# A change to a kernel

A Trainium2 kernel in Tile. Each change is traced through the code before it is run; then its result is given, and at the end why.

## The kernel

This version passes the check below.

~~~python
import math
from contextlib import ExitStack
import concourse.bass as bass
import concourse.tile as tile
from concourse import mybir
from concourse.masks import make_identity
from concourse._compat import with_exitstack
F32 = mybir.dt.float32
BF16 = mybir.dt.bfloat16
I32 = mybir.dt.int32
AF = mybir.ActivationFunctionType
ALU = mybir.AluOpType
AX = mybir.AxisListType
PSUM = bass.MemoryType.PSUM
EPS = 1e-5
Q = 127.0
MAGIC = 12582912.0
RSQRT_SEED = float(0x5F3759DF)
ENG = mybir.EngineType
ORDERED = (ENG.PE, ENG.DVE, ENG.Activation, ENG.SP)
LOG_EXP = "natural_log_exp_and_others"
@with_exitstack
def xattn_ffn_kernel(
    ctx: ExitStack,
    tc: tile.TileContext,
    x: bass.AP,
    cT: bass.AP,
    wq: bass.AP,
    wk: bass.AP,
    wv: bass.AP,
    wo: bass.AP,
    gq: bass.AP,
    gk: bass.AP,
    w1T: bass.AP,
    b1: bass.AP,
    w2T: bass.AP,
    b2: bass.AP,
    out: bass.AP,
):
    nc = tc.nc
    P = 128
    B, S, C = x.shape
    CC, SK = cT.shape[1:]
    INNER = wq.shape[1]
    D = gq.shape[0]
    F = w1T.shape[1]
    KC, KCC, KF = C // P, CC // P, F // P
    HG = 4
    NG = INNER // (HG * D)
    GW = HG * D
    NJ = 3
    SKP = NJ * P
    ROWS = [min(P, SK - j * P) for j in range(NJ)]
    BK = 32
    NB = P // BK
    HB = BK // 2
    NF = S // HB
    BP = 2
    NPAIR = B // BP
    TP = BP * S
    NW = 512
    PIECE = 2048
    NP = KC * F // PIECE
    block = nc.cur_bb.bb
    first = len(block.instructions)
    def in_written_order():
        last = {}
        edge = mybir.DependencyInfo(mybir.DependencyClass.NoSync, mybir.DependencyReason.DATA)
        for ins in list(block.instructions)[first:]:
            if ins.engine in ORDERED:
                if ins.engine in last:
                    tc.add_manual_dep(ins, last[ins.engine], edge, reason="order")
                last[ins.engine] = ins.name
    const = ctx.enter_context(tc.tile_pool(name="const", bufs=1))
    small = ctx.enter_context(tc.tile_pool(name="small", bufs=3))
    wpool = ctx.enter_context(tc.tile_pool(name="wpool", bufs=1))
    work = ctx.enter_context(tc.tile_pool(name="work", bufs=2))
    ffn = ctx.enter_context(tc.tile_pool(name="ffn", bufs=1))
    dram = ctx.enter_context(tc.tile_pool(name="dram", bufs=2, space=bass.MemoryType.DRAM))
    ps_mm = ctx.enter_context(tc.tile_pool(name="ps_mm", bufs=3, space=PSUM))
    ps_tr = ctx.enter_context(tc.tile_pool(name="ps_tr", bufs=1, space=PSUM))
    ps_sc = ctx.enter_context(tc.tile_pool(name="ps_sc", bufs=4, space=PSUM))
    def mm_tile(name):
        return ps_mm.tile([P, NW], F32, tag="mm", name=name)
    def tr_tile(name):
        return ps_tr.tile([P, NW], F32, tag="tr", name=name)
    def trh_tile(name, i):
        pool, tag = ((ps_tr, "tr"), (ps_mm, "mm"))[i % 2]
        return pool.tile([P, 2 * NW], BF16, tag=tag, name=name)
    nc.scalar.preload_act_table_set(LOG_EXP)
    ident = const.tile([P, P], F32, name="ident")
    make_identity(nc, ident)
    ident_h = const.tile([P, P], BF16, name="ident_h")
    nc.vector.tensor_copy(ident_h, ident)
    ones = const.tile([P, 1], F32, name="ones")
    nc.vector.memset(ones, 1.0)
    eps = const.tile([P, 1], F32, name="eps")
    nc.vector.memset(eps, EPS)
    eps_d = const.tile([P, 1], F32, name="eps_d")
    nc.vector.memset(eps_d, D * EPS)
    gq_sb = const.tile([D, 1], F32, name="gq_sb")
    gk_sb = const.tile([D, 1], F32, name="gk_sb")
    gqk = const.tile([D, 1], F32, name="gqk")
    w1q = const.tile([P, KC, F], BF16, name="w1q")
    w2q = const.tile([P, KF, C], BF16, name="w2q")
    absw1 = const.tile([P, 1], F32, name="absw1")
    absw2 = const.tile([P, 1], F32, name="absw2")
    b1_sb = const.tile([S, F], F32, name="b1_sb")
    b2_sb = const.tile([S, C], F32, name="b2_sb")
    def rsqrt(y, ss, rows, n, scale, eps_t):
        a = small.tile([P, 16], F32, tag="rs_a", name="rs_a")[:rows, :n]
        g = small.tile([P, 16], F32, tag="rs_g", name="rs_g")[:rows, :n]
        t = small.tile([P, 16], F32, tag="rs_t", name="rs_t")[:rows, :n]
        u = small.tile([P, 16], F32, tag="rs_u", name="rs_u")[:rows, :n]
        nc.scalar.activation(t, ss, AF.Ln, bias=eps_t[:rows], scale=scale)
        nc.vector.tensor_scalar(a, ss, scale, eps_t[:rows], ALU.mult, ALU.add)
        nc.scalar.activation(g, t, AF.Exp, scale=-0.5)
        nc.vector.tensor_tensor(u, g, g, ALU.mult)
        nc.vector.scalar_tensor_tensor(u, u, -0.5, a, ALU.mult, ALU.mult)
        nc.vector.scalar_tensor_tensor(y, u, 1.5, g, ALU.add, ALU.mult)
    def layernorm_stats(src, mv):
        st = small.tile([S, 6], F32, tag="bn", name="bn")
        nc.vector.bn_stats(out=st, in_=src)
        nc.vector.bn_aggr(out=mv, in_=st)
    def quant_scale(absmax, rows):
        s = small.tile([P, 1], F32, tag="qs", name="qs")[:rows]
        nc.vector.reciprocal(s, absmax)
        nc.vector.tensor_scalar(s, s, Q, None, ALU.mult)
        return s
    p_bufs = []
    for n in range(HG):
        p_bufs.append(const.tile([P, SKP], F32, name=f"probs_{n}"))
        nc.vector.memset(p_bufs[n], 0.0)
    def load_wq(g):
        wq_t = wpool.tile([P, KC, GW], F32, tag="wq", name=f"wq_{g}")
        nc.sync.dma_start(
            out=wq_t, in_=wq[:, bass.ts(g % NG, GW)].rearrange("(k p) n -> p k n", p=P)
        )
        return wq_t
    def load_wk(g):
        wk_t = wpool.tile([P, KCC, GW], F32, tag="wk", name=f"wk_{g}", bufs=2)
        nc.sync.dma_start(
            out=wk_t, in_=wk[:, bass.ts(g % NG, GW)].rearrange("(k p) n -> p k n", p=P)
        )
        return wk_t
    def load_wvo(g):
        cols = bass.ts(g % NG, GW)
        wv_t = wpool.tile([P, KCC, GW], F32, tag="wv", name=f"wv_{g}")
        wo_t = wpool.tile([P, HG, C], F32, tag="wo", name=f"wo_{g}")
        nc.sync.dma_start(out=wv_t, in_=wv[:, cols].rearrange("(k p) n -> p k n", p=P))
        nc.sync.dma_start(out=wo_t, in_=wo[cols, :].rearrange("(h p) c -> p h c", p=P))
        return wv_t, wo_t
    def load_ctx(b):
        t = work.tile([P, KCC, SKP], F32, tag="cT", name=f"cT_{b}", bufs=3)
        nc.vector.memset(t[:, :, SK:], 0.0)
        nc.sync.dma_start(out=t[:, :, :SK], in_=cT[b].rearrange("(k p) s -> p k s", p=P))
        return t
    def load_x(p, tag):
        t = work.tile([S, BP, C], F32, tag=tag, name=f"{tag}_{p}", bufs=1)
        nc.sync.dma_start(out=t, in_=x[p * BP : (p + 1) * BP].rearrange("b s c -> s b c"))
        return t
    def weight_piece(srcT, width, i, tag):
        st = ffn.tile([P, PIECE], F32, tag="hid", name=f"stage_{tag}_{i}")
        n_k = PIECE // width
        nc.sync.dma_start(
            out=st.rearrange("p (k n) -> p k n", n=width),
            in_=srcT[i * n_k * P : (i + 1) * n_k * P, :].rearrange("(k p) n -> p k n", p=P),
        )
        return st
    def weight_absmax(srcT, width, i, pm, absmax, tag):
        st = weight_piece(srcT, width, i, f"{tag}_max")
        yield
        nc.vector.tensor_reduce(pm[:, i : i + 1], st, AX.X, ALU.max, apply_absolute_value=True)
        if i == NP - 1:
            pm1 = small.tile([P, 1], F32, tag="pm1", name=f"pm1_{tag}")
            nc.vector.tensor_reduce(pm1, pm, AX.X, ALU.max)
            nc.gpsimd.partition_all_reduce(absmax, pm1, P, bass.bass_isa.ReduceOp.max)
    def weight_quantize(srcT, width, i, absmax, dst, tag):
        st = weight_piece(srcT, width, i, f"{tag}_q")
        yield
        nc.vector.tensor_scalar(st, st, quant_scale(absmax, P), MAGIC, ALU.mult, ALU.add)
        nc.vector.tensor_scalar(dst[:, bass.ts(i, PIECE)], st, MAGIC, Q, ALU.subtract, ALU.min)
    weight_jobs = []
    for srcT, width, absmax, dst, tag in (
        (w1T, F, absw1, w1q.rearrange("p k n -> p (k n)"), "w1"),
        (w2T, C, absw2, w2q.rearrange("p k n -> p (k n)"), "w2"),
    ):
        pm = const.tile([P, NP], F32, name=f"pm_{tag}")
        for i in range(NP):
            weight_jobs.append(lambda a=(srcT, width, i, pm, absmax, tag): weight_absmax(*a))
        for i in range(NP):
            weight_jobs.append(lambda a=(srcT, width, i, absmax, dst, tag): weight_quantize(*a))
    def normed_tokens(p, x_t):
        mv = small.tile([S, BP, 2], F32, tag="mv", name=f"mv_{p}")
        for i in range(BP):
            layernorm_stats(x_t[:, i, :], mv[:, i, :])
            yield
        rstd = small.tile([S, BP], F32, tag="rstd", name=f"rstd_{p}")
        rsqrt(rstd, mv[:, :, 1], S, BP, 1.0, eps)
        yield
        xns = []
        for i in range(BP):
            xn = x_t[:, i, :]
            nc.vector.tensor_scalar(xn, xn, mv[:, i, 0:1], rstd[:, i : i + 1], ALU.subtract, ALU.mult)
            xns.append(xn)
        yield xns
    def channels_first(p, i, xn, xnT):
        pt = tr_tile(f"pxn_{p}_{i}")
        for k in range(KC):
            nc.tensor.transpose(pt[:, k * S : (k + 1) * S], xn[:, k * P : (k + 1) * P], ident[:S, :S])
        nc.scalar.copy(
            xnT[:, :, i * S : (i + 1) * S], pt[:, : KC * S].rearrange("p (k s) -> p k s", s=S)
        )
    def context_rows(b, cT_t):
        c_t = work.tile([P, NJ, CC], F32, tag="c", name=f"c_{b}", bufs=3)
        for j0, j1 in ((0, 2), (2, 3)):
            pt = tr_tile(f"pc_{b}_{j0}")
            for j in range(j0, j1):
                for k in range(KCC):
                    nc.tensor.transpose(
                        pt[:, (j - j0) * CC + k * P : (j - j0) * CC + (k + 1) * P],
                        cT_t[:, k, j * P : (j + 1) * P], ident,
                    )
            nc.scalar.copy(
                c_t[:, j0:j1, :].rearrange("p j c -> p (j c)"), pt[:, : (j1 - j0) * CC]
            )
            yield c_t
    queried = {}
    def queries(G, wq_t, xnT, h0):
        if h0 == 0:
            queried[G] = [work.tile([D, HG, TP], F32, tag="qT", name=f"qT_{G}"), None, []]
        pq = mm_tile(f"pq_{G}_{h0}")
        for h in range(h0, h0 + 2):
            for k in range(KC):
                nc.tensor.matmul(
                    pq[:, (h - h0) * TP : (h - h0 + 1) * TP], wq_t[:, k, h * D : (h + 1) * D],
                    xnT[:, k, :], start=(k == 0), stop=(k == KC - 1),
                )
        sq = work.tile([D, 2, TP], F32, tag="qsq", name=f"qsq_{G}_{h0}")
        nc.scalar.activation(sq.rearrange("p h t -> p (h t)"), pq[:, : 2 * TP], AF.Square)
        queried[G][2].append(sq)
        yield
        nc.vector.tensor_scalar(
            queried[G][0][:, h0 : h0 + 2, :].rearrange("p h t -> p (h t)"), pq[:, : 2 * TP],
            gqk, None, ALU.mult,
        )
    def query_sums(G):
        pss = ps_sc.tile([P, NW], F32, tag="sc", name=f"pss_{G}")
        for h in range(HG):
            for i in range(BP):
                col = i * HG + h
                nc.tensor.matmul(
                    pss[:S, col : col + 1], queried[G][2][h // 2][:, h % 2, i * S : (i + 1) * S], ones,
                    start=True, stop=True,
                )
        yield
        rq = work.tile([S, BP * HG], F32, tag="rq", name=f"rq_{G}")
        rsqrt(rq, pss[:S, : BP * HG], S, BP * HG, 1.0, eps_d)
        queried[G][1] = rq
    def keys(u, cT_t, wk_t):
        kk = work.tile([P, NJ, GW], F32, tag="kk", name=f"kk_{u}")
        ss = small.tile([P, NJ, HG], F32, tag="kss", name=f"kss_{u}")
        for j in range(NJ):
            pk = mm_tile(f"pkk_{u}_{j}")
            for k in range(KCC):
                nc.tensor.matmul(
                    pk[:, :GW], cT_t[:, k, j * P : (j + 1) * P], wk_t[:, k, :],
                    start=(k == 0), stop=(k == KCC - 1),
                )
            nc.scalar.copy(kk[:, j, :], pk[:, :GW])
            sq = work.tile([P, GW], F32, tag="ksq", name=f"ksq_{u}_{j}")
            nc.scalar.activation(sq, pk[:, :GW], AF.Square)
            nc.vector.tensor_reduce(ss[:, j, :], sq.rearrange("p (h d) -> p h d", d=D), AX.X, ALU.add)
            yield
        rk = small.tile([P, NJ, HG], F32, tag="rk", name=f"rk_{u}")
        rsqrt(rk.rearrange("p j h -> p (j h)"), ss.rearrange("p j h -> p (j h)"), P, NJ * HG, 1.0 / D, eps)
        yield
        kz = work.tile([P, NB, NJ, HG, BK], F32, tag="kz", name=f"kz_{u}", bufs=1)
        for j in range(NJ):
            kv = kk[:, j, :].rearrange("p (h d) -> p h d", d=D)
            nc.vector.tensor_tensor(kv, kv, rk[:, j, :].unsqueeze(2).to_broadcast([P, HG, D]), ALU.mult)
            nc.vector.transpose(
                kz[:, :, j, :, :].rearrange("p a h r -> p h a r"),
                kk[:, j, :].rearrange("p (h a r) -> p h a r", h=HG, r=BK),
            )
            if j == NJ - 1:
                kd = dram.tile([NB, BK, NB, NJ * HG * BK], F32, tag="kd", name=f"kd_{u}")
                for i in range(NB):
                    nc.sync.dma_start(
                        out=kd[:, :, i, :].rearrange("a d n -> d a n"),
                        in_=kz[i * BK : (i + 1) * BK, :, :, :, :].rearrange("d a j h r -> d a (j h r)"),
                    )
                kds[u] = kd
            yield
    def fetch_keys(u, kd):
        kT = work.tile([D, NB, NJ, HG, BK], F32, tag="kT", name=f"kT_{u}")
        nc.sync.dma_start(
            out=kT.rearrange("p i j h r -> p (i j h r)"), in_=kd.rearrange("a d i n -> (a d) (i n)")
        )
        return kT
    def attention_probs(u, qT, rq, kT):
        i = u % BP
        sc, total = [], small.tile([S, HG], F32, tag="total", name=f"total_{u}")
        for h in range(HG):
            sc.append(ps_sc.tile([P, NW], F32, tag="sc", name=f"sc_{u}_{h}"))
            nc.tensor.matmul(
                sc[h][:S, : SKP].rearrange("p (j i r) -> p j i r", j=NJ, r=BK), qT[:, h, i * S : (i + 1) * S],
                kT[:, :, :, h, :].rearrange("p i j r -> p j i r"), start=True, stop=True,
            )
        for h0 in range(0, HG, 2):
            scale = rq[:, i * HG + h0 : i * HG + h0 + 2]
            top = small.tile([S, 2], F32, tag="top", name=f"top_{u}_{h0}")
            for h in range(2):
                nc.vector.tensor_reduce(top[:, h : h + 1], sc[h0 + h][:S, :SK], AX.X, ALU.max, negate=True)
            bias = small.tile([S, 2], F32, tag="bias", name=f"bias_{u}_{h0}")
            nc.vector.tensor_tensor(bias, top, scale, ALU.mult)
            for h in range(2):
                nc.scalar.activation(
                    p_bufs[h0 + h][:S, :SK], sc[h0 + h][:S, :SK], AF.Exp, bias=bias[:, h : h + 1],
                    scale=scale[:, h : h + 1], accum_out=total[:, h0 + h : h0 + h + 1],
                )
        yield
        inv = small.tile([S, HG], F32, tag="inv", name=f"inv_{u}")
        nc.vector.reciprocal(inv, total)
        yield
        for h in range(HG):
            nc.scalar.mul(p_bufs[h][:S, :SK], p_bufs[h][:S, :SK], inv[:, h : h + 1])
    def send_probs(u):
        pz = work.tile([P, NB, 2, NJ, HG, HB], F32, tag="pz", name=f"pz_{u}", bufs=1)
        for h in range(HG):
            nc.vector.transpose(
                pz[:, :, :, :, h, :].rearrange("p a f j q -> p j a f q"),
                p_bufs[h].rearrange("p (j a r) -> p j a r", j=NJ, r=BK),
            )
        pd = dram.tile([NB, BK, NF, NJ * HG * HB], F32, tag="pd", name=f"pd_{u}")
        for i in range(NB):
            n = min(2, NF - 2 * i)
            nc.sync.dma_start(
                out=pd[:, :, 2 * i : 2 * i + n, :].rearrange("a r f n -> r a (f n)"),
                in_=pz[i * BK : (i + 1) * BK, :, :n, :, :, :].rearrange("r a f j h q -> r a (f j h q)"),
            )
        return pd
    def probs_tile(u):
        return work.tile([P, NF, NJ, HG, HB], F32, tag="pT", name=f"pT_{u}")
    def fetch_probs(u, pd):
        pT = probs_tile(u)
        nc.sync.dma_start(
            out=pT.rearrange("p f j h q -> p (f j h q)"), in_=pd.rearrange("a r f n -> (a r) (f n)")
        )
        return pT
    def probs_T(u):
        pT = probs_tile(u)
        for h in range(HG):
            pp = mm_tile(f"pp_{u}_{h}")
            for j in range(NJ):
                nc.tensor.transpose(
                    pp[:, j * S : (j + 1) * S], p_bufs[h][:S, j * P : (j + 1) * P], ident[:S, :S]
                )
            dst = pT[:, :, :, h, :].rearrange("p f j q -> p j f q")
            src = pp[:, : NJ * S].rearrange("p (j f q) -> p j f q", j=NJ, q=HB)
            if h % 2:
                nc.vector.tensor_copy(dst, src)
            else:
                nc.scalar.copy(dst, src)
        return pT
    weighed = {}
    def weigh_context(u, c_t, pT, k):
        G, i = divmod(u, BP)
        if (i, k) == (0, 0):
            weighed[G] = work.tile([P, KCC, HG, BP, S], F32, tag="wc", name=f"wc_{G}", bufs=1)
        pu = mm_tile(f"pu_{u}_{k}")
        for j in range(NJ):
            nc.tensor.matmul(
                pu[:, : HG * S], c_t[: ROWS[j], j, k * P : (k + 1) * P],
                pT[: ROWS[j], :, j, :, :].rearrange("p f h q -> p f (h q)"),
                start=(j == 0), stop=(j == NJ - 1),
            )
        yield
        nc.scalar.copy(
            weighed[G][:, k, :, i, :].rearrange("p h (f q) -> p f h q", q=HB),
            pu[:, : HG * S].rearrange("p (f h q) -> p f h q", h=HG, q=HB),
        )
    oTs, aTs = {}, {}
    def values(G, wv_t, h0, i=None):
        if G not in oTs:
            oTs[G] = work.tile([D, HG, TP], F32, tag="oT", name=f"oT_{G}", bufs=1)
        wc = weighed[G]
        lo, n = (0, TP) if i is None else (i * S, S)
        step = NW // n
        po = mm_tile(f"po_{G}_{h0}_{lo}")
        for h in range(h0, h0 + step):
            for k in range(KCC):
                nc.tensor.matmul(
                    po[:, (h - h0) * n : (h - h0 + 1) * n], wv_t[:, k, h * D : (h + 1) * D],
                    wc[:, k, h, :, :].rearrange("p b s -> p (b s)")[:, lo : lo + n],
                    start=(k == 0), stop=(k == KCC - 1),
                )
        nc.scalar.copy(
            oTs[G][:, h0 : h0 + step, lo : lo + n],
            po[:, : step * n].rearrange("p (h t) -> p h t", t=n),
        )
    def project_out(G, wo_t, c0, i=None):
        p, g = divmod(G, NG)
        if p not in aTs:
            aTs[p] = work.tile([P, KC, TP], F32, tag="aT", name=f"aT_{p}", bufs=1)
        lo, n = (0, TP) if i is None else (i * S, S)
        step = NW // n
        pw = mm_tile(f"pw_{G}_{c0}_{lo}")
        for c in range(c0, c0 + step):
            for h in range(HG):
                nc.tensor.matmul(
                    pw[:, (c - c0) * n : (c - c0 + 1) * n], wo_t[:, h, c * P : (c + 1) * P],
                    oTs[G][:, h, lo : lo + n], start=(h == 0), stop=(h == HG - 1),
                )
        yield
        dst = aTs[p][:, c0 : c0 + step, lo : lo + n]
        src = pw[:, : step * n].rearrange("p (c t) -> p c t", t=n)
        if g == 0:
            nc.vector.tensor_copy(dst, src)
        else:
            nc.vector.tensor_tensor(dst, dst, src, ALU.add)
    def row_absmax(src, name):
        m = small.tile([S, 1], F32, tag="rowmax", name=name)
        nc.vector.tensor_reduce(m, src, AX.X, ALU.max, apply_absolute_value=True)
        return m
    def dequant_scale(m, absw, name):
        d = small.tile([S, 1], F32, tag="deq", name=name, bufs=4)
        nc.vector.tensor_scalar(d, m, absw[:S], 1.0 / (Q * Q), ALU.mult, ALU.mult)
        return d
    def quantize_rows(dst, t, absmax):
        nc.vector.tensor_scalar(t, t, quant_scale(absmax, S), MAGIC, ALU.mult, ALU.add)
        nc.vector.tensor_scalar(dst, t, MAGIC, Q, ALU.subtract, ALU.min)
    def transpose_rows(dst, src, k0, n, name, i=0):
        pt = trh_tile(f"{name}_{k0}", i)
        for k in range(k0, k0 + n):
            nc.tensor.transpose(
                pt[:, (k - k0) * S : (k - k0 + 1) * S], src[:, k * P : (k + 1) * P], ident_h[:S, :S]
            )
        nc.vector.tensor_copy(dst[:, k0 : k0 + n, :].rearrange("p k s -> p (k s)"), pt[:, : n * S])
    def residual(p, i, x2):
        pa = tr_tile(f"pa_{p}_{i}")
        for c in range(KC):
            nc.tensor.transpose(pa[:S, c * P : (c + 1) * P], aTs[p][:, c, i * S : (i + 1) * S], ident)
        nc.vector.tensor_tensor(x2[:, i, :], x2[:, i, :], pa[:S, :C], ALU.add)
    class FeedForward:
        def __init__(self, p, i, x2):
            self.p, self.i, self.x2 = p, i, x2[:, i, :]
            self.all_x2 = x2
            self.n = f"{p}_{i}"
        def add(self):
            residual(self.p, self.i, self.all_x2)
        def stats(self, mv, rstd):
            self.mv, self.rstd = mv, rstd
        def quantize_in(self):
            n = self.n
            xn = ffn.tile([S, C], F32, tag="y", name=f"xn2_{n}")
            nc.vector.tensor_scalar(xn, self.x2, self.mv[:, 0:1], self.rstd, ALU.subtract, ALU.mult)
            m = row_absmax(xn, f"m1_{n}")
            self.d1 = dequant_scale(m, absw1, f"d1_{n}")
            self.xq = ffn.tile([S, C], BF16, tag="xq", name=f"xq_{n}")
            quantize_rows(self.xq, xn, m)
        def turn_in(self, i=0):
            self.xqT = ffn.tile([P, KC, S], BF16, tag="xqT", name=f"xqT_{self.n}")
            transpose_rows(self.xqT, self.xq, 0, KC, f"pxq_{self.n}", i)
        def bias_out(self):
            nc.vector.tensor_tensor(self.x2, self.x2, b2_sb, ALU.add)
        def hidden(self, n):
            if n == 0:
                self.hid = ffn.tile([P, PIECE], F32, tag="hid", name=f"hid_{self.n}")[:S, :]
            cols = bass.ts(n, NW)
            ph = mm_tile(f"ph_{self.n}_{n}")
            for k in range(KC):
                nc.tensor.matmul(
                    ph[:S, :], self.xqT[:, k, :], w1q[:, k, cols], start=(k == 0), stop=(k == KC - 1)
                )
            yield
            nc.vector.scalar_tensor_tensor(
                self.hid[:, cols], ph[:S, :], self.d1, b1_sb[:, cols], ALU.mult, ALU.add
            )
        def gelu(self):
            nc.scalar.activation(self.hid, self.hid, AF.Gelu_apprx_tanh)
            nc.scalar.preload_act_table_set(LOG_EXP)
        def largest(self):
            self.m = row_absmax(self.hid, f"m2_{self.n}")
            self.d2 = dequant_scale(self.m, absw2, f"d2_{self.n}")
        def quantize_hidden(self):
            self.hq = ffn.tile([S, F], BF16, tag="hq", name=f"hq_{self.n}")
            quantize_rows(self.hq, self.hid, self.m)
            self.hqT = ffn.tile([P, KF, S], BF16, tag="hqT", name=f"hqT_{self.n}")
        def turn_hidden(self, half, i=0):
            transpose_rows(self.hqT, self.hq, half * KF // 2, KF // 2, f"phq_{self.n}", i)
        def output(self):
            py = mm_tile(f"py_{self.n}")
            for k in range(KF):
                nc.tensor.matmul(
                    py[:S, :C], self.hqT[:, k, :], w2q[:, k, :], start=(k == 0), stop=(k == KF - 1)
                )
            yield
            y = ffn.tile([S, C], F32, tag="y", name=f"y_{self.n}")
            nc.vector.scalar_tensor_tensor(y, py[:S, :C], self.d2, self.x2, ALU.mult, ALU.add)
            nc.sync.dma_start(out=out[self.p * BP + self.i], in_=y)
    def pair_stats(p, x2):
        mv = small.tile([S, BP, 2], F32, tag="mv2", name=f"mv2_{p}", bufs=2)
        rstd = small.tile([S, BP], F32, tag="rstd2", name=f"rstd2_{p}", bufs=2)
        for i in range(BP):
            layernorm_stats(x2[:, i, :], mv[:, i, :])
        rsqrt(rstd, mv[:, :, 1], S, BP, 1.0, eps)
        return [(mv[:, i, :], rstd[:, i : i + 1]) for i in range(BP)]
    NGG = NPAIR * NG
    NU = NGG * BP
    cTs, cs, kds, kTs, pTs, pds = {}, {}, {}, {}, {}, {}
    wqs, wks, wvos, xs, xnTs = {}, {}, {}, {}, {}
    def batch_of(u):
        return u // (NG * BP) * BP + u % BP
    def run(gen):
        for _ in gen:
            pass
    def make_keys(u):
        return keys(u, cTs[batch_of(u)], wks[u // BP]) if u < NU else iter(())
    jobs = iter(weight_jobs)
    staged = []
    def weight_job():
        if staged:
            run(staged.pop())
        job = next(jobs, None)
        if job is not None:
            staged.append(job())
            next(staged[0])
    wks[0] = load_wk(0)
    cTs[0] = load_ctx(0)
    xs[0] = load_x(0, "x1")
    cTs[1] = load_ctx(1)
    wqs[0] = load_wq(0)
    nc.sync.dma_start(out=gq_sb, in_=gq.rearrange("(d o) -> d o", o=1))
    nc.sync.dma_start(out=gk_sb, in_=gk.rearrange("(d o) -> d o", o=1))
    wks[1] = load_wk(1)
    xnTs[0] = work.tile([P, KC, TP], F32, tag="xnT", name="xnT_0")
    tok = normed_tokens(0, xs[0])
    k0, k1, k2 = make_keys(0), make_keys(1), make_keys(2)
    next(k0)
    next(k0)
    next(tok)
    next(k0)
    next(tok)
    next(k0)
    next(tok)
    xns = next(tok)
    next(k1)
    next(k0)
    next(k1)
    channels_first(0, 0, xns[0], xnTs[0])
    next(k0)
    next(k1)
    channels_first(0, 1, xns[1], xnTs[0])
    next(k0)
    next(k1)
    nc.vector.tensor_tensor(gqk, gq_sb, gk_sb, ALU.mult)
    next(k2)
    q0 = queries(0, wqs[0], xnTs[0], 0)
    q1 = queries(0, wqs[0], xnTs[0], 2)
    next(q0)
    next(k1)
    run(q0)
    next(k2)
    next(k1)
    next(k2)
    next(q1)
    kTs[0] = fetch_keys(0, kds.pop(0))
    next(k1)
    next(k2)
    run(q1)
    wqs[1] = load_wq(1)
    c0, c1 = context_rows(0, cTs[0]), context_rows(1, cTs[1])
    cs[0] = next(c0)
    ssum = query_sums(0)
    next(ssum)
    next(k2)
    run(ssum)
    run(c0)
    next(k2)
    cs[1] = next(c1)
    next(k2)
    kTs[1] = fetch_keys(1, kds.pop(1))
    run(c1)
    ff, x2 = [], None
    for u in range(NU):
        G, i = divmod(u, BP)
        p, g = divmod(G, NG)
        at = (g, i)
        end = u == NU - 1
        fed = bool(ff)
        at_probs = attention_probs(u, *queried[G][:2], kTs.pop(u))
        next(at_probs)
        if u > 0 and u + 1 < NU:
            kTs[u + 1] = fetch_keys(u + 1, kds.pop(u + 1))
        if u > 0:
            pTs[u - 1] = fetch_probs(u - 1, pds.pop(u - 1))
        pu = []
        if u > 1:
            pu = [weigh_context(u - 2, cs[batch_of(u - 2)], pTs[u - 2], k) for k in range(KCC)]
            next(pu[0])
        if fed:
            if at == (1, 1):
                ff[0].quantize_in()
            elif at == (2, 1):
                ff[0].quantize_hidden()
            elif at == (3, 0):
                ff[1].quantize_in()
            elif at == (3, 1):
                ff[1].largest()
                if p == NPAIR - 1:
                    ff[1].quantize_hidden()
        if p + 1 < NPAIR and at == (2, 0):
            tok = normed_tokens(p + 1, xs[p + 1])
            next(tok)
            next(tok)
            next(tok)
        next(at_probs)
        for w in pu[:1]:
            run(w)
        if p + 1 < NPAIR and at == (2, 1):
            xnTs[p + 1] = work.tile([P, KC, TP], F32, tag="xnT", name=f"xnT_{p + 1}")
            channels_first(p + 1, 0, xns[0], xnTs[p + 1])
        if at == (0, 1) and p > 0:
            crows = context_rows(p * BP + 1, cTs[p * BP + 1])
            next(crows)
        if at == (3, 1) and p + 1 < NPAIR:
            crows = context_rows(p * BP + 2, cTs[p * BP + 2])
            next(crows)
        for w in pu[1:]:
            next(w)
        run(at_probs)
        for w in pu[1:]:
            run(w)
        pTs.pop(u - 2, None)
        if not end:
            pds[u] = send_probs(u)
        if fed and at == (1, 1):
            ff[0].bias_out()
        if fed and at == (3, 0):
            ff[1].bias_out()
        if 2 <= u <= 10:
            weight_job()
        if u == 9:
            nc.sync.dma_start(out=b1_sb, in_=b1.partition_broadcast(S))
            nc.sync.dma_start(out=b2_sb, in_=b2.partition_broadcast(S))
        if i == 0 and G > 0:
            wvos[G - 1] = load_wvo(G - 1)
        if i == 0 and G + 2 < NGG:
            wks[G + 2] = load_wk(G + 2)
        if i == 1 and G + 2 < NGG:
            wqs[G + 2] = load_wq(G + 2)
        if p + 1 < NPAIR:
            if at == (1, 0):
                xs[p + 1] = load_x(p + 1, "x1")
                cTs[(p + 1) * BP] = load_ctx((p + 1) * BP)
            if at == (2, 0):
                cTs[(p + 1) * BP + 1] = load_ctx((p + 1) * BP + 1)
        kg = make_keys(u + 2) if u > 0 else iter(())
        turn = None
        if fed and at == (2, 1):
            turn = ff[0]
        if fed and at == (0, 0):
            turn = ff[1]
        next(kg, None)
        if p + 1 < NPAIR and at == (2, 1):
            channels_first(p + 1, 1, xns[1], xnTs[p + 1])
        if (at == (0, 1) and p > 0) or (at == (3, 1) and p + 1 < NPAIR):
            cs[p * BP + 1 + (g > 0)] = next(crows)
            run(crows)
        next(kg, None)
        if turn:
            turn.turn_hidden(0)
        next(kg, None)
        if turn:
            turn.turn_hidden(1)
        if fed and at == (1, 1):
            ff[0].turn_in()
        if fed and at == (3, 0):
            ff[1].turn_in()
        next(kg, None)
        def hidden_two(f, n):
            h = [f.hidden(m) for m in (n, n + 1)]
            next(h[0])
            next(h[1])
            return h
        if i == 0:
            q = [queries(G + 1, wqs[G + 1], xnTs[(G + 1) // NG], h0) for h0 in (0, 2)] if G + 1 < NGG else []
            hs = []
            for a in q[:1]:
                next(a)
            next(kg, None)
            for a in q[:1]:
                run(a)
            if fed and at == (1, 0):
                ff[0].add()
            if fed and at == (3, 0):
                hs = hidden_two(ff[1], 0)
            if fed and at == (0, 0):
                o = ff[1].output()
                next(o)
            next(kg, None)
            for h in hs:
                run(h)
            for a in q[1:]:
                next(a)
            next(kg, None)
            for a in q[1:]:
                run(a)
            if fed and at == (0, 0):
                run(o)
                ff = []
            if fed and at == (1, 0):
                ff[1].add()
                for f, s in zip(ff, pair_stats(p - 1, x2)):
                    f.stats(*s)
            if fed and at == (3, 0):
                hs = hidden_two(ff[1], 2)
                for h in hs:
                    run(h)
                ff[1].gelu()
        else:
            v = wvos.get(G - 1)
            hs = []
            if v:
                values(G - 1, v[0], 0)
            next(kg, None)
            if fed and at == (1, 1):
                hs = hidden_two(ff[0], 0)
            for h in hs:
                run(h)
            next(kg, None)
            if v:
                values(G - 1, v[0], 2)
            if fed and at == (1, 1):
                hs = hidden_two(ff[0], 2)
            if fed and at == (2, 1):
                o = ff[0].output()
                next(o)
            ss_next = query_sums(G + 1) if G + 1 < NGG else iter(())
            next(ss_next, None)
            if fed and end:
                ff[1].turn_hidden(0)
                ff[1].turn_hidden(1)
            for h in hs:
                run(h)
            run(ss_next)
            next(kg, None)
            if fed and at == (1, 1):
                ff[0].gelu()
            pw = [project_out(G - 1, v[1], c0) for c0 in (0, 2)] if v else []
            for w in pw[:1]:
                next(w)
            if fed and at == (2, 1):
                run(o)
            for w in pw[:1]:
                run(w)
            for w in pw[1:]:
                run(w)
            if fed and end:
                run(ff[1].output())
            wvos.pop(G - 1, None)
            if v and g == 0:
                x2 = load_x(p - 1, "x2")
                ff = [FeedForward(p - 1, n, x2) for n in range(BP)]
        if fed:
            if at == (2, 0):
                ff[0].largest()
            if at == (3, 1) and not end:
                ff[1].quantize_hidden()
        if p + 1 < NPAIR and at == (2, 0):
            xns = next(tok)
        if 2 <= u <= 10:
            weight_job()
    last = NGG - 1
    p = NPAIR - 1
    wv_t, wo_t = load_wvo(last)
    x2 = load_x(p, "x2")
    ff = [FeedForward(p, i, x2) for i in range(BP)]
    stats = []
    for i in range(BP):
        stats.append((
            small.tile([S, 2], F32, tag="mv3", name=f"mv3_{i}", bufs=2),
            small.tile([S, 1], F32, tag="rstd3", name=f"rstd3_{i}", bufs=2),
        ))
        ff[i].stats(*stats[i])
    def norm(i):
        ff[i].add()
        layernorm_stats(ff[i].x2, stats[i][0])
        rsqrt(stats[i][1], stats[i][0][:, 1:2], S, 1, 1.0, eps)
    for k in range(KCC):
        run(weigh_context(NU - 2, cs[batch_of(NU - 2)], pTs[NU - 2], k))
    pTs[NU - 1] = probs_T(NU - 1)
    values(last, wv_t, 0, 0)
    run(weigh_context(NU - 1, cs[batch_of(NU - 1)], pTs[NU - 1], 0))
    run(project_out(last, wo_t, 0, 0))
    run(weigh_context(NU - 1, cs[batch_of(NU - 1)], pTs[NU - 1], 1))
    norm(0)
    ff[0].quantize_in()
    values(last, wv_t, 0, 1)
    run(project_out(last, wo_t, 0, 1))
    ff[0].turn_in()
    m4s = [small.tile([S, F // NW], F32, tag="m4", name=f"m4_{i}", bufs=2) for i in range(BP)]
    def activate(f, n, m4):
        cols = bass.ts(n, NW)
        run(f.hidden(n))
        nc.scalar.activation(f.hid[:, cols], f.hid[:, cols], AF.Gelu_apprx_tanh)
    def piece_max(f, n, m4):
        nc.vector.tensor_reduce(
            m4[:, n : n + 1], f.hid[:, bass.ts(n, NW)], AX.X, ALU.max, apply_absolute_value=True
        )
    def end_scale(f, m4):
        f.m = small.tile([S, 1], F32, tag="rowmax", name=f"m2_{f.n}")
        nc.vector.tensor_reduce(f.m, m4, AX.X, ALU.max)
        f.qs = quant_scale(f.m, S)
        f.d2 = dequant_scale(f.m, absw2, f"d2_{f.n}")
        f.hq = ffn.tile([S, F], BF16, tag="hq", name=f"hq_{f.n}")
        f.hqT = ffn.tile([P, KF, S], BF16, tag="hqT", name=f"hqT_{f.n}")
    def end_piece(f, n):
        cols = bass.ts(n, NW)
        nc.vector.tensor_scalar(f.hid[:, cols], f.hid[:, cols], f.qs, MAGIC, ALU.mult, ALU.add)
        nc.vector.tensor_scalar(f.hq[:, cols], f.hid[:, cols], MAGIC, Q, ALU.subtract, ALU.min)
        pt = trh_tile(f"phq_{f.n}_{n}", n)
        for k in range(NW // P):
            nc.tensor.transpose(
                pt[:, k * S : (k + 1) * S], f.hq[:, n * NW + k * P : n * NW + (k + 1) * P], ident_h[:S, :S]
            )
        nc.scalar.copy(
            f.hqT[:, n * (NW // P) : (n + 1) * (NW // P), :].rearrange("p k s -> p (k s)"),
            pt[:, : NW // P * S],
        )
    norm(1)
    activate(ff[0], 0, m4s[0])
    ff[1].quantize_in()
    activate(ff[0], 1, m4s[0])
    ff[1].turn_in()
    activate(ff[0], 2, m4s[0])
    piece_max(ff[0], 0, m4s[0])
    activate(ff[0], 3, m4s[0])
    for n in range(1, F // NW):
        piece_max(ff[0], n, m4s[0])
    end_scale(ff[0], m4s[0])
    for n in range(F // NW):
        end_piece(ff[0], n)
    ff[0].bias_out()
    o = ff[0].output()
    activate(ff[1], 0, m4s[1])
    activate(ff[1], 1, m4s[1])
    next(o)
    piece_max(ff[1], 0, m4s[1])
    activate(ff[1], 2, m4s[1])
    piece_max(ff[1], 1, m4s[1])
    activate(ff[1], 3, m4s[1])
    run(o)
    for n in range(2, F // NW):
        piece_max(ff[1], n, m4s[1])
    end_scale(ff[1], m4s[1])
    for n in range(F // NW):
        end_piece(ff[1], n)
    ff[1].bias_out()
    run(ff[1].output())
    in_written_order()
def kernel(**inputs):
    import numpy as np
    import concourse.bacc as bacc
    from concourse.bass_utils import run_bass_kernel_spmd
    given = {
        "x": inputs["x"],
        "ctxT": np.asarray(inputs["ctx_1024"]).transpose(0, 2, 1),
        "wq": inputs["L0_xattn_Wq"],
        "wk": inputs["L0_xattn_Wk"],
        "wv": inputs["L0_xattn_Wv"],
        "wo": inputs["L0_xattn_Wo"],
        "gq": inputs["L0_xattn_gq"],
        "gk": inputs["L0_xattn_gk"],
        "w1T": np.asarray(inputs["L0_ffn_W1"]).T,
        "b1": inputs["L0_ffn_B1"],
        "w2T": np.asarray(inputs["L0_ffn_W2"]).T,
        "b2": inputs["L0_ffn_B2"],
    }
    nc = bacc.Bacc("TRN2", target_bir_lowering=False, num_devices=1)
    arrays, args = {}, []
    for name, a in given.items():
        a = np.ascontiguousarray(a)
        arrays[f"in_{name}"] = a
        args.append(nc.dram_tensor(f"in_{name}", a.shape, mybir.dt.from_np(a.dtype), kind="ExternalInput").ap())
    shape = np.shape(inputs["x"])
    args.append(nc.dram_tensor("out_0", shape, F32, kind="ExternalOutput").ap())
    with tile.TileContext(nc) as tc:
        xattn_ffn_kernel(tc, *args)
    r = run_bass_kernel_spmd(nc, [arrays], core_ids=[0])
    return r.results[0]["out_0"]
~~~

## The check

Each version is built for the chip and then run in the instruction-level simulator with its race detector on. The run must end, and the outputs must be finite and agree with the reference within bounds. A version can fail by a data race, a semaphore race, a deadlock, NaN or inf, wrong values, a read of memory that it has not written, or a refusal by the build. The simulator fills memory that was never written with NaN and refuses most reads of bytes that still belong to an earlier tile. Tile gives a tile its slot at its first write; tiles of one tag take their slots in the order in which the code first writes them, while other ready work may be reordered; a deadlock over slots is found when the kernel is built. The race detector takes semaphore waits and drains, with what follows from them, as order. Queue order serves between TensorE's matmuls and transposes, except in the row-tile case below; on another engine it does not order a compute instruction's write after an earlier compute instruction's read, whatever the distance. It also counts as data races, when nothing orders them, two engines on one PSUM bank and 32-partition quadrant, reads included; two matmuls from different row tiles of one tiling mode into one bank and quadrant; and two Pool instructions in which different Q7 cores both read or both write the same 16 partitions, the cores being counted from each operand's start partition. A wait on an engine's compute instruction covers its earlier compute instructions. Most reads of SBUF or PSUM bytes last written under another tensor's name are refused, padding included.

## Change 1, to the kernel above

~~~diff
--- before.py
+++ after.py
@@ -639,7 +639,7 @@
             ff[0].bias_out()
         if fed and at == (3, 0):
             ff[1].bias_out()
-        if 2 <= u <= 10:
+        if 4 <= u <= 9:
             weight_job()
         if u == 9:
             nc.sync.dma_start(out=b1_sb, in_=b1.partition_broadcast(S))
@@ -669,11 +669,9 @@
             cs[p * BP + 1 + (g > 0)] = next(crows)
             run(crows)
         next(kg, None)
+        next(kg, None)
         if turn:
             turn.turn_hidden(0)
-        next(kg, None)
-        if turn:
-            turn.turn_hidden(1)
         if fed and at == (1, 1):
             ff[0].turn_in()
         if fed and at == (3, 0):
@@ -692,18 +690,20 @@
             next(kg, None)
             for a in q[:1]:
                 run(a)
+            if turn:
+                turn.turn_hidden(1, 1)
             if fed and at == (1, 0):
                 ff[0].add()
             if fed and at == (3, 0):
                 hs = hidden_two(ff[1], 0)
-            if fed and at == (0, 0):
-                o = ff[1].output()
-                next(o)
             next(kg, None)
             for h in hs:
                 run(h)
             for a in q[1:]:
                 next(a)
+            if fed and at == (0, 0):
+                o = ff[1].output()
+                next(o)
             next(kg, None)
             for a in q[1:]:
                 run(a)
@@ -725,6 +725,8 @@
             if v:
                 values(G - 1, v[0], 0)
             next(kg, None)
+            if turn:
+                turn.turn_hidden(1, 1)
             if fed and at == (1, 1):
                 hs = hidden_two(ff[0], 0)
             for h in hs:
@@ -734,11 +736,11 @@
                 values(G - 1, v[0], 2)
             if fed and at == (1, 1):
                 hs = hidden_two(ff[0], 2)
+            ss_next = query_sums(G + 1) if G + 1 < NGG else iter(())
+            next(ss_next, None)
             if fed and at == (2, 1):
                 o = ff[0].output()
                 next(o)
-            ss_next = query_sums(G + 1) if G + 1 < NGG else iter(())
-            next(ss_next, None)
             if fed and end:
                 ff[1].turn_hidden(0)
                 ff[1].turn_hidden(1)
@@ -770,7 +772,7 @@
                 ff[1].quantize_hidden()
         if p + 1 < NPAIR and at == (2, 0):
             xns = next(tok)
-        if 2 <= u <= 10:
+        if 2 <= u <= 12:
             weight_job()
     last = NGG - 1
     p = NPAIR - 1
~~~

### Trace

1. The hunks, in order.
- a. The first `weight_job()` guard goes from `2 <= u <= 10` to `4 <= u <= 9`. It touches tag "hid", `pm`, `absw1`, `absw2`, `w1q`, `w2q`.
- b. The third `next(kg, None)` moves ahead of `turn_hidden(0)`; `turn_hidden(1)` leaves. Tags "tr", "mm".
- c. For i == 0, `turn_hidden(1, 1)` is added after `run(q[0])`; `trh_tile` with i=1 takes tag "mm".
- d. `ff[1].output()` and `next(o)` at (0,0) move after `next(q[1])`. Tile `py`, tag "mm".
- e. For i == 1, `turn_hidden(1, 1)` is added after the fifth `next(kg)`.
- f. `query_sums` ("sc") starts before `ff[0].output()`.
- g. The last `weight_job()` guard widens to `2 <= u <= 12`.

2. Sizes. The input shapes are not printed. `hidden_two(f, 0)` and `hidden_two(f, 2)` cover four pieces of 512, and `hid` is PIECE wide, so F = 2048. `project_out` runs c0 in (0, 2) with step 2, so KC = 4 and C = 512. NP = 4·2048/2048 = 4, giving 16 jobs: 0-3 w1 max, 4-7 w1 quantize, 8-11 w2 max, 12-15 w2 quantize. `at` reaches g = 3, so NG = 4, eight u per pair.

3. Call count. Call n finishes job n-2 and stages job n-1, so 17 calls are needed. The old code has 18. The new code has 6 + 11 = 17. Enough in number; the timing differs.

4. Calls by u: u=2 call 1, u=3 call 2, u=4..9 calls 3-14 (two each), u=10 call 15, u=11 call 16, u=12 call 17. Job 7 ends at call 9 (u=7), so `w1q` is complete early. Job 11 ends at call 13 (u=9), writing `absw2`. Job 14 is staged at the end of u=10 and finished at the end of u=11. Job 15 is staged at the end of u=11 and finished at the end of u=12.

5. When the feed-forward runs. `if v and g == 0` builds `ff` at i=1, G=4, so u=9. Then u=10 is (1,0), u=11 is (1,1), u=12 is (2,0), u=13 is (2,1). `w2q` is first read by `ff[0].output()` at u=13, after call 17. `absw2` is read in `largest()` at u=12, after u=9. The weight values arrive in time.

6. Do the staging tiles and `hid` fit one slot? `weight_piece` uses `ffn.tile([P, PIECE], F32, tag="hid", ...)`, `hidden` uses `ffn.tile([P, PIECE], F32, tag="hid", ...)`, and the pool has `bufs=1`. In the old code all jobs ended by u=10, before any `hid`. In the new code, in written order:
- End of u=10: the DMA writes `stage_w2_q_2` and takes the slot.
- u=11, `hidden_two(ff[0], 0)` then `run(h)`: the VectorE `scalar_tensor_tensor(self.hid[:, cols], ...)` is the first write of `hid_0_0` and needs that slot.
- End of u=11: call 16 writes the two VectorE `tensor_scalar` instructions on `st`, the last users of `stage_w2_q_2`.

7. Can the scheduler pull those two `tensor_scalar` ahead? `in_written_order()` chains every instruction of each engine in `ORDERED = (ENG.PE, ENG.DVE, ENG.Activation, ENG.SP)` to its predecessor with `add_manual_dep`. Both sides are on DVE. The `hid` write waits for the release of `stage_w2_q_2`; the release waits for the `tensor_scalar` pair; the pair is chained behind the `hid` write. The cycle is closed on every schedule.

8. A second cycle follows. `stage_w2_q_3` is written at the end of u=11 and needs the slot of `hid_0_0`, whose last reader is `quantize_hidden()` at u=13. The DVE quantize of job 15 at the end of u=12 waits on that DMA and precedes u=13 in the DVE chain.

9. Hunk c, "mm" has three slots. `pq` of q[0] is fully read by `run(a)` before the new `trh_tile`, and `transpose_rows` copies its tile out at once. A [128, 1024] bf16 tile is 2 KiB, one bank. `hqT` half 1 is written before `next(o)`, which now stands later. The move is sound.

10. Hunk d. At (0,0) `pq` of q[1] and `py` are live together, two of three slots; the seventh `next(kg)` allocates no "mm" tile. `run(a)` and `run(o)` free both.

11. Hunks b, e, f. At (2,1) half 1 is turned before `ff[0].output()` is started. `pss` takes an "sc" slot after the four `sc` tiles were read by the Exp instructions earlier in the same u. At `end`, `at` is (3,1), `turn` is None, and the two calls under `fed and end` stay. No read loses its writer.

12. Weighing. The PSUM reorderings close on the lines above, and the weight values are complete before use. The single "hid" slot is held across u=11 by a staged piece whose readers are chained behind the write that needs the slot. This needs a second pair, which `BP`-pair loops with `weight_job` at u up to 10 imply. A deadlock over slots is found when the kernel is built, so the forecast is a deadlock reported before any simulation.

Verdict before the run: it deadlocks (chance of passing: 3 in 100).

### Result

The version deadlocked.

~~~text
DeadlockException: Deadlock detected!
Tile ph_0_0_3_2145 (needed by I-2146, InstMatmult from kernel.py::473) is waiting for a slot of tag 'mm' of pool 'ps_mm' (bufs=3); all of that tag's slots are held by ph_0_0_0_2120, ph_0_0_1_2125, ph_0_0_2_2140.
Tile hid_0_0_2119 (needed by I-2130, InstTensorScalarPtr from kernel.py::477) is waiting for a slot of tag 'hid' of pool 'ffn' (bufs=1); all of that tag's slots are held by stage_w2_q_2_1998.
If the tiles on a line above must be live at the same time, raise bufs= for their tag or give some of them another tag.
  line 891, in kernel: with tile.TileContext(nc) as tc:
~~~

## Trying a fix

Steps 6 and 7 found it: `hid_0_0_2119`, needed by I-2130, waits for `stage_w2_q_2_1998`; the message's `ph_0_0_3_2145` line is the backlog behind it. The `2 <= u <= 12` guard, after `4 <= u <= 9`, set it off. All 17 calls must end by u=10.

~~~diff
--- before.py
+++ after.py
@@ -640,5 +640,5 @@
         if fed and at == (3, 0):
             ff[1].bias_out()
-        if 4 <= u <= 9:
+        if 3 <= u <= 10:
             weight_job()
         if u == 9:
@@ -773,5 +773,5 @@
         if p + 1 < NPAIR and at == (2, 0):
             xns = next(tok)
-        if 2 <= u <= 12:
+        if 2 <= u <= 10:
             weight_job()
     last = NGG - 1
~~~

The guards give 8 + 9 = 17 calls. Call 17, at the end of u=10, quantizes job 15, so the single "hid" slot has no staged reader left when `hid_0_0` is first written at u=11. No tile is added. The main risk is a fault hidden in the moved transposes and outputs: "mm" holds at most `pq` and `py` together at (0,0), within three slots, and every transposed half precedes its output. Passing is likely. Chance of passing: 92 in 100.

The patched version passed the check.

The run confirms that the slot deadlock is gone and that no second fault showed; the patched version was not run on a chip. The patch cures the fault and gives up the weight calls at u=11 and u=12 and the first guard's start at u=4. Set beside the kernel before the change, it drops only the first guard's call at u=2, so most of the shift of the weight jobs is taken back while the other moves stay. "All 17 calls must end by u=10" is too strong: a last call at the first guard of u=11 also precedes `hidden_two`. The PSUM moves passed together; none was tested alone.

## Why change 1 failed

With `bufs=1`, the last reader of one "hid" tile has to come before the first write of the next. Tile supplies the slot wait, which the message states; `in_written_order()` supplies the VectorE chain, known from the code. Before the change both guards ended at u=10 and call 17 finished the last job there, so every staging tile was released before `hidden` ran at u=11.

On a chip. The build stops while the instructions are being ordered, so no program exists and nothing reaches a chip.

The trace in hindsight. Steps 6 and 7 decided it and hold. The second cycle, of step 8, is not in the message and was never reached by a run; the patched version stages nothing after u=10 and so lacks it. The trace did not foresee the message's "mm" line, a consequence of the blocked `hid` writes. Steps 2 and 12 inferred F, KC, NP, NG and a second pair from the code, the shapes being left out; the message bears out the timing. The patched version keeps the moves of steps 9 to 11, which clears them together for the check as far as the run enters them. `ff` is first filled at u=9, so the branch at (0, 0) with `fed` set is first entered at u=16; that takes a third pair, and the shapes that would show one are left out.

To carry over. When a change shifts the loop trips at which a staged job runs, count the calls trip by trip and compare the place of the last use of each staging tile with that of the first write of the next tile that takes its slot. A cycle closes when that use cannot run until after the waiting write. Where the kernel pins an engine to written order, a use placed later on that engine than the waiting write is such a case.
